# A change to a kernel

A Trainium2 kernel in raw Bass. Each change is traced through the code before it is run; then its result is given, and at the end why.

## The inputs

From the reference program:

~~~python
kernel_name = 'mk_decoder_preln_d2_seqx_r4_00baa5'
~~~

The reference program's inputs, by name, type and shape:

~~~text
x: float32 [2, 1024, 256]
ctx_768: float32 [2, 154, 192]
L0_attn_w_q: float32 [16, 16]
L0_attn_b_q: float32 [16, 16]
L0_attn_phi_q: float32 [16, 16]
L0_attn_w_k: float32 [16, 16]
L0_attn_b_k: float32 [16, 16]
L0_attn_phi_k: float32 [16, 16]
L0_attn_w_v: float32 [16, 16]
L0_attn_b_v: float32 [16, 16]
L0_attn_w_out: float32 [256]
L0_attn_b_out: float32 [256]
L0_xattn_ln1_g: float32 [256]
L0_xattn_ln1_b: float32 [256]
L0_xattn_ln2_g: float32 [192]
L0_xattn_ln2_b: float32 [192]
L0_xattn_Wq: float32 [256, 256]
L0_xattn_bq: float32 [256]
L0_xattn_Wk: float32 [192, 256]
L0_xattn_bk: float32 [256]
L0_xattn_Wv: float32 [192, 256]
L0_xattn_bv: float32 [256]
L0_xattn_Wo: float32 [256, 256]
L0_xattn_bo: float32 [256]
L0_ffn_gate_weight: float32 [8, 256]
L0_ffn_e_score_correction_bias: float32 [8]
L0_ffn_gate_proj: float32 [8, 128, 256]
L0_ffn_up_proj: float32 [8, 128, 256]
L0_ffn_down_proj: float32 [8, 256, 128]
L1_attn_q_w: float32 [256, 256]
L1_attn_q_b: float32 [256]
L1_attn_k_w: float32 [256, 256]
L1_attn_k_b: float32 [256]
L1_attn_v_w: float32 [256, 512]
L1_attn_v_b: float32 [512]
L1_attn_g_w: float32 [256, 512]
L1_attn_g_b: float32 [512]
L1_attn_o_w: float32 [512, 256]
L1_attn_o_b: float32 [256]
L1_xattn_Wq: float32 [256, 512]
L1_xattn_Wk: float32 [192, 512]
L1_xattn_Wv: float32 [192, 512]
L1_xattn_Wo: float32 [512, 256]
L1_xattn_bo: float32 [256]
L1_ffn_k0: bool [512, 1024]
L1_ffn_k1: bool [1024, 1024]
L1_ffn_k2: bool [1024, 256]
L1_ffn_s0: float32 []
L1_ffn_s1: float32 []
L1_ffn_s2: float32 []
~~~

## The kernel

This version passes the check below. Parts that the changes do not touch are left out, as marked.

~~~python
from contextlib import ExitStack
import itertools
import math
import numpy as np
import concourse.bass as bass
from concourse import mybir
from concourse.alu_op_type import AluOpType as ALU
ACT = mybir.ActivationFunctionType
F32 = mybir.dt.float32
F16 = mybir.dt.float16
BF16 = mybir.dt.bfloat16
U8 = mybir.dt.uint8
U32 = mybir.dt.uint32
AX_X = mybir.AxisListType.X
P = 128
B, S, D = 2, 1024, 256
NT = B * S // P
# ... lines 18 to 43 left out
        self.eng, self.sem, self.base, self.seen = eng, sem, 0, 0
# ... lines 45 to 51 left out
        self.before = self.base + self.seen
# ... lines 53 to 56 left out
def wait(eng, sem, n):
    if not (isinstance(n, int) and n <= 0):
        eng.wait_ge(sem, n)
QUADS, SLOTS, EXPS = 8, 9, 12
RING = 24
ROOT2 = math.sqrt(2.0)
QUADS, SLOTS, EXPS = 8, 9, 12
RING = 24
ROOT2 = math.sqrt(2.0)
QUADS, SLOTS, EXPS = 8, 9, 12
RING = 24
ROOT2 = math.sqrt(2.0)
PER_RADIAN = TABLE / (2 * math.pi)
QUADS, SLOTS, EXPS = 8, 9, 12
RING = 24
ROOT2 = math.sqrt(2.0)
PER_RADIAN = TABLE / (2 * math.pi)
QUADS, SLOTS, EXPS = 8, 9, 12
RING = 24
ROOT2 = math.sqrt(2.0)
PER_RADIAN = TABLE / (2 * math.pi)
def table_attention(nc, x, ins, early):
    with ExitStack() as ctx:
        sb = lambda n, s, d=F32: ctx.enter_context(nc.sbuf_tensor(f"t_{n}", s, d))
        signals = ctx.enter_context(Signals(nc))
        sem = lambda n: signals.new(f"t_{n}")
        ps = lambda n, s, d=F32: ctx.enter_context(nc.psum_tensor(f"t_{n}", s, d))
        ident = sb("ident", [P, P])
# ... lines 85 to 93 left out
        pT = sb("pT", [P, RING, 512])
# ... lines 95 to 129 left out
        GROUPS = QUADS // 2
# ... lines 131 to 217 left out
        def _(v):
# ... lines 219 to 226 left out
            def variances(b):
# ... lines 228 to 230 left out
                s0, s1, s2, s3 = (sm[:, k, tiles] for k in range(4))
# ... lines 232 to 235 left out
                v.scalar_tensor_tensor(s3, s1, 1.0 / D, s0, ALU.mult, ALU.add).then_inc(var_ready, 1)
# ... lines 237 to 243 left out
            def normalise(t0, t1, done):
                for t in range(t0, t1):
                    v.tensor_scalar(xn[:, t], x[:, t, :], sm[:, 2, t:t + 1], sm[:, 4, t:t + 1],
                                    ALU.subtract, ALU.mult).then_inc(done, 1)
# ... lines 248 to 328 left out
            def copy_o(g, j):
                v.wait_ge(weighed, SLOTS * g + LAST_SLOT[j] + 1)
# ... lines 331 to 346 left out
            def pre_o(n):
                t0, tiles, c0, wide = place_of(n)
# ... lines 349 to 356 left out
            def post_o(n):
                t0, tiles, c0, wide = place_of(n)
# ... lines 359 to 455 left out
        def _(a):
# ... lines 457 to 493 left out
            def copy_o(g, j):
                a.wait_ge(weighed, SLOTS * g + LAST_SLOT[j] + 1)
                if g:
                    a.wait_ge(ot_turned, 2 * (g - 1) + j + 1)
                a.copy(oT[:, j, :], ot[j][:]).then_inc(ot_copied, 1)
# ... lines 499 to 507 left out
            for h in range(2):
# ... lines 509 to 514 left out
                for c, (w, parts) in enumerate(((cosines, cos_parts), (sines, sin_parts))):
                    a.wait_ge(formed, 2 * h + 1 + c)
                    a.copy(parts[:, :, 0, 512 * h:512 * h + 512], piece(w)).then_inc(rounded, 1)
# ... lines 518 to 634 left out
CTX, CK = 154, 192
# ... lines 636 to 639 left out
class Rows:
    RING = 4
    def __init__(self, nc, ctx, signals, name, x, room):
        sb = lambda n, s, d=F32: ctx.enter_context(nc.sbuf_tensor(f"{name}_{n}", s, d))
        sem = lambda n: signals.new(f"{name}_{n}")
# ... lines 645 to 696 left out
    def high(self, a, n):
        if n % 2 == 0:
            a.wait_ge(self.nm_ready, n // 2 + 1)
        for t in (2 * n, 2 * n + 1):
            wait(a, self.turned, t - self.RING + 1)
            a.activation(self.xh[:, t % self.RING, 0, :], self.x[:, t, :], ACT.Identity, bias=self.sm[:, 0, t:t + 1], scale=self.sm[:, 3, t:t + 1]).then_inc(self.xh_ready, 1)
    def low(self, v, own, n):
# ... lines 704 to 706 left out
        for t in (2 * n, 2 * n + 1):
            v.wait_ge(own.sem, own.base + own.seen - 1 + t % 2)
            v.wait_ge(self.xh_ready, t + 1)
            wait(v, self.turned, t - self.RING + 1)
            v.tensor_tensor(self.xh[:, t % self.RING, 1, :], self.xn[:, t % 2, :], self.xh[:, t % self.RING, 0, :], ALU.subtract).then_inc(self.xn_ready, 1)
# ... lines 712 to 717 left out
    def copy(self, a, t, d):
        a.wait_ge(self.turned, t + 1)
        a.copy(self.tile(t), d.rearrange("p (c k) -> p c k", c=4)).then_inc(self.xT_ready, 1)
QSCALE = (512 // 8) ** -0.5 / WGAIN
class Opening:
    SPANS, FIRST = ((0, 4), (4, 10), (10, NT)), 2
    def __init__(self, signals, x, room):
        sem = lambda n: signals.new(f"op_{n}")
# ... lines 726 to 729 left out
        self.ident = room[:, 1280:1280 + P]
        self.qT = room[:, 1408:2432].rearrange("p (t c k) -> p t c k", t=2, c=4)
# ... lines 732 to 762 left out
    def normalise(self, a, t):
        a.wait_ge(self.nm_ready, 1 + sum(t >= n for n, _ in self.SPANS[1:]))
        wait(a, self.x_turned, t - 1)
        a.activation(self.xn[:, t % 2, :], self.x[:, t, :], ACT.Identity, bias=self.sm[:, 0, t:t + 1], scale=self.sm[:, 3, t:t + 1]).then_inc(self.normed, 1)
# ... lines 767 to 774 left out
    def high(self, a, t, ps):
        a.wait_ge(self.x_turned, t + 1)
        a.copy(self.xT[:, t % 2, 0:2, :], ps[:, 0:D].rearrange("p (c k) -> p c k", c=2)).then_inc(self.x_high, 1)
# ... lines 778 to 780 left out
    def project(self, t_, t, keys, psq):
        if t >= self.FIRST:
            t_.wait_ge(self.q_copied, t)
        t_.wait_ge(self.x_split, t + 1)
        for ec in range(4):
            for c in range(2):
                for px, pw in ((0, 0), (0, 1), (1, 0)):
                    last = t_.matmul(psq[:, P * ec:P * ec + P], keys.wq16[:, pw, c, P * ec:P * ec + P], self.xT[:, t % 2, 2 * px + c, :],
                                     start=(ec + c + px + pw == 0), stop=(c + px == 2), skip_group_check=True)
        last.then_inc(self.q_ready, 1)
    def copy_q(self, a, t, psq):
        a.wait_ge(self.q_ready, t + 1)
        a.mul(self.qT[:, t % 2].rearrange("p c k -> p (c k)"), psq[:], QSCALE).then_inc(self.q_copied, 1)
class Early:
    def __init__(self, nc, ctx, signals):
        sb = lambda n, s, d=F32: ctx.enter_context(nc.sbuf_tensor(f"ce_{n}", s, d))
# ... lines 797 to 822 left out
class Keys:
    NH, SLOTS = 8, 10
# ... lines 825 to 829 left out
        sb = lambda n, s, d=F32: ctx.enter_context(nc.sbuf_tensor(f"ck_{n}", s, d))
        sem = lambda n: signals.new(f"ck_{n}")
        self.kT = sb("kT", [P, 4, B * CTX])
# ... lines 833 to 852 left out
        self.ident = ahead.ident
        self.cT, self.ps = cT, psum
# ... lines 855 to 902 left out
        ps = self.ps[:, i % 2, :]
# ... lines 904 to 920 left out
    def step_high(self, a, i):
        kind, c = self.STEPS[i]
        a.wait_ge(self.prod, i + 1)
        if kind == "k":
            a.mul(self.kT[:, c, :], self.ps[:, i % 2, 0:B * CTX], 1.0 / WGAIN).then_inc(self.k_used, 1)
# ... lines 926 to 934 left out
    def step_product(self, t_, i):
        mm = t_.matmul
        kind, c = self.STEPS[i]
        ps = self.ps[:, i % 2, :]
# ... lines 939 to 971 left out
def single_attention(nc, x, ins, lent, keys, ahead, early, routes):
    SCALE = E1 ** -0.5
    PAIRS, RINGS = NT // 2, 4
    SPANS = ((0, 4), (4, 10), (10, NT))
    CHUNKS = ((0, P), (P, P), (2 * P, B * CTX - 2 * P))
    LO = Keys.LO_ROW
    THREE = ((0, 0), (0, 1), (1, 0))
    with ExitStack() as ctx:
        sb = lambda n, s, d=F32: ctx.enter_context(nc.sbuf_tensor(f"c0_{n}", s, d))
        signals = ctx.enter_context(Signals(nc))
        sem = lambda n: signals.new(f"c0_{n}")
        ps = lambda n, s, d=F32: ctx.enter_context(nc.psum_tensor(f"c0_{n}", s, d))
# ... lines 984 to 998 left out
        mx, rec = sb("mx", [P, 2, 2]), sb("rec", [P, 2, 2, 2])
        pn = sb("pn", [P, 2, 2, 2, P])
        pT = sb("pT", [P, 2, 2, 4, P], F16)
# ... lines 1002 to 1004 left out
        psx, pss, pst, pso, extra = ps("psx", [P, 512]), ps("pss", [P, 2, 512]), ps("pst", [P, 512]), ps("pso", [P, 512]), ps("extra", [P, 512])
        keys.borrow(ahead, early.cT, ps("keys", [P, 2, 512]))
        ident = keys.ident
# ... lines 1008 to 1018 left out
        scored, max_ready, exp_done, rec_ready, p_turned, p_high, p_split = (
            sem(n) for n in ("scored", "max_ready", "exp_done", "rec_ready", "p_turned", "p_high", "p_split"))
        out_ready, x_done = sem("out_ready"), sem("x_done")
# ... lines 1022 to 1032 left out
        def inside(p):
            return 0 <= p < PAIRS
        def two(a):
            return a.rearrange("p (b k) -> p b k", b=B)
        def tokens(k):
            c0, n = CHUNKS[k]
# ... lines 1039 to 1056 left out
        def _(g):
# ... lines 1058 to 1073 left out
            g.memset(pn[:, :, :, 1, :], 0.0).then_inc(made, 1)
# ... lines 1075 to 1087 left out
        def _(v):
# ... lines 1089 to 1129 left out
            def x_low(p):
                if inside(p):
                    v.wait_ge(x_high, p + 1)
                    v.tensor_tensor(xT[:, p % RINGS, 2:4, :], psx[:].rearrange("p (c k) -> p c k", c=2), xT[:, p % RINGS, 0:2, :], ALU.subtract).then_inc(x_split, 1)
            def maxima(p):
                if inside(p):
                    v.wait_ge(scored, p + 1)
                    wait(v, exp_done, p - 1)
                    v.tensor_reduce(mx[:, p % 2, :], two(pss[:, p % 2, 0:2 * CTX]), AX_X, ALU.max, negate=True).then_inc(max_ready, 1)
            def shares(p):
                if inside(p):
                    q = p % 2
                    v.wait_ge(exp_done, p + 1)
# ... lines 1143 to 1145 left out
            def p_low(p):
                if inside(p):
                    q = p % 2
                    v.wait_ge(p_high, p + 1)
                    v.tensor_tensor(pT[:, q, 1].rearrange("p s k -> p (s k)"), pst[:], pT[:, q, 0].rearrange("p s k -> p (s k)"), ALU.subtract).then_inc(p_split, 1)
            def add(p):
                if inside(p):
                    v.wait_ge(out_ready, p + 1)
                    v.wait_ge(rec_ready, p + 1)
                    for i in range(2):
                        t = 2 * p + i
                        last = v.scalar_tensor_tensor(x[:, t, :], pso[:, D * i:D * i + D], rec[:, p % 2, 1, i:i + 1], x[:, t, :], ALU.mult, ALU.add)
                    last.then_inc(x_done, 1)
            def woven(s):
                if s in WEIGH_OUT:
                    vo_low(WEIGH_OUT.index(s))
# ... lines 1162 to 1189 left out
            x_low(0)
# ... lines 1191 to 1204 left out
            v.scalar_tensor_tensor(row[r], extra[r, 0:B * CTX], SCALE, row_high[r], ALU.mult, ALU.subtract).then_inc(row_ready, 1)
            offsets(1)
            x_low(1)
            keys.low_of(v, 2)
            keys.low_of(v, 3)
            for s in STEPS:
# ... lines 1211 to 1213 left out
                p_low(s - 1)
                maxima(s + 1)
                if s >= 0:
                    x_low(s + 2)
# ... lines 1218 to 1243 left out
        def _(a):
# ... lines 1245 to 1247 left out
            def normalise(p):
                if inside(p):
                    a.wait_ge(nm_ready, 1 + sum(2 * p >= t0 for t0, _ in SPANS[1:]))
                    wait(a, x_turned, p - 1)
                    for t in (2 * p, 2 * p + 1):
                        a.activation(xn[:, t % 4, :], x[:, t, :], ACT.Identity, bias=sm[:, 0, t:t + 1], scale=sm[:, 3, t:t + 1]).then_inc(normed, 1)
            def high_x(p):
                if inside(p):
                    a.wait_ge(x_turned, p + 1)
                    wait(a, scored, p - RINGS + 1)
                    a.copy(xT[:, p % RINGS, 0:2, :], psx[:].rearrange("p (c k) -> p c k", c=2)).then_inc(x_high, 1)
# ... lines 1259 to 1264 left out
            def exps(p):
                if inside(p):
                    q = p % 2
                    a.wait_ge(max_ready, p + 1)
                    a.wait_ge(made, 6)
                    wait(a, p_turned, p - 1)
                    wait(a, rec_ready, p - 1)
                    for i in range(2):
                        flat = pn[:, q, i].rearrange("p s k -> p (s k)")
                        last = a.activation(flat[:, 0:CTX], pss[:, q, CTX * i:CTX * i + CTX], ACT.Exp, bias=mx[:, q, i:i + 1], scale=1.0, accum_out=flat[:, CTX:CTX + 1])
                    last.then_inc(exp_done, 1)
            def high_p(p):
                if inside(p):
                    a.wait_ge(p_turned, p + 1)
                    wait(a, out_ready, p - 1)
                    a.copy(pT[:, p % 2, 0].rearrange("p s k -> p (s k)"), pst[:]).then_inc(p_high, 1)
            def woven(s):
                if s in WEIGH_OUT:
                    b = WEIGH_OUT.index(s)
# ... lines 1284 to 1290 left out
            normalise(0)
# ... lines 1292 to 1296 left out
            normalise(1)
# ... lines 1298 to 1305 left out
            a.copy(c16[:, 0, 0, :], full[:, 0, :]).then_inc(c_high, 1)
# ... lines 1307 to 1319 left out
            a.mul(row_high[r], extra[r, 0:B * CTX], SCALE).then_inc(row_hi, 1)
            a.mul(row[0:1], extra[0:1, 0:B * CTX], SCALE).then_inc(row_hi, 1)
            high_x(1)
            normalise(2)
# ... lines 1324 to 1326 left out
            for s in STEPS:
                woven(s)
                exps(s + 1)
# ... lines 1330 to 1332 left out
                high_p(s)
                high_x(s + 3)
                normalise(s + 4)
# ... lines 1336 to 1346 left out
                if s in (7, 8):
                    for t in (2 * s - 14, 2 * s - 13):
                        routes.copy(a, t, TURNED[t % 2])
# ... lines 1350 to 1352 left out
        def _(t_):
            mm = t_.matmul
            def parted(d, pairs):
                todo = [(l[:, pl], r[:, pr]) for l, r in pairs for pl, pr in THREE]
                for n, (l, r) in enumerate(todo):
                    last = mm(d, l, r, start=(n == 0), stop=(n == len(todo) - 1))
                return last
            def turn_x(p):
                if inside(p):
                    t_.wait_ge(normed, 2 * p + 2)
                    wait(t_, x_split, p)
                    for c in range(2):
                        for i in range(2):
                            last = t_.transpose(psx[:, 2 * P * c + P * i:2 * P * c + P * i + P], xn[:, (2 * p + i) % 4, P * c:P * c + P], ident[:])
                    last.then_inc(x_turned, 1)
            def project(n):
                w = wk16 if n < 2 else wv16
                c = n % 2
                if n == 0:
                    t_.wait_ge(c_split, 2)
                    t_.wait_ge(in_split, 4)
                    t_.wait_ge(c_mid, 1)
                    t_.wait_ge(c_ends, 2)
                if n >= 2:
                    t_.wait_ge(in_split, 4)
                    t_.wait_ge(a_split, n - 1)
                parted(KV_BANK[n], [(w[0:r, :, ch, P * c:P * c + P], c16[0:r, :, ch, :]) for ch, r in ((0, P), (1, CK - P))]).then_inc(kv_made, 1)
            def score(p):
                if inside(p):
                    b, q, r = p // (PAIRS // B), p % 2, p % RINGS
                    t_.wait_ge(x_split, p + 1)
                    wait(t_, exp_done, p - 1)
                    for i in range(2):
                        d = pss[:, q, CTX * i:CTX * i + CTX]
                        for c in range(2):
                            for px, pw in THREE:
                                mm(d, xT[:, r, 2 * px + c, P * i:P * i + P], A[:, pw, c, b, :], start=(i + c + px + pw == 0), stop=False, skip_group_check=True)
                        last = mm(d, one16[:], row[:, CTX * b:CTX * b + CTX], start=False, stop=True, skip_group_check=True)
                    last.then_inc(scored, 1)
            def turn_p(p):
                if inside(p):
                    t_.wait_ge(exp_done, p + 1)
                    wait(t_, p_split, p)
                    if p == 0:
                        t_.wait_ge(kv_split, 3)
                    for k in range(4):
                        last = t_.transpose(pst[:, P * k:P * k + P], pn[:, p % 2, k // 2, k % 2, :], ident[:])
                    last.then_inc(p_turned, 1)
            def output(p):
                if inside(p):
                    b, q = p // (PAIRS // B), p % 2
                    t_.wait_ge(p_split, p + 1)
                    wait(t_, x_done, p)
                    if p % (PAIRS // B) == 0:
                        t_.wait_ge(vo_split, b + 1)
                    for i in range(2):
                        for k in range(2):
                            for pa, pw in THREE:
                                last = mm(pso[:, D * i:D * i + D], pT[:, q, pa, 2 * i + k, :], VO[:, pw, b, k, :],
                                          start=(i + k + pa + pw == 0), stop=(k + pa == 2), skip_group_check=True)
                    last.then_inc(out_ready, 1)
            def woven(s):
                if s in WEIGH_OUT:
                    weigh_out(WEIGH_OUT.index(s))
                for i in WOVEN.get(s, ()):
                    keys.step_product(t_, i)
            def weigh_out(b):
# ... lines 1420 to 1428 left out
                for n, (ec, (pv, pw)) in enumerate((ec, pp) for ec in range(2) for pp in THREE):
                    mm(d[:, 0:D], v16[:, pv, ec, CTX * b:CTX * b + P], wo16[:, pw, ec, :], start=(n == 0), stop=(n == 5), skip_group_check=True)
                mm(d[:, D:2 * D], keys.pick, bo16[:], start=False, stop=False, skip_group_check=True)
                for n, (ec, (pv, pw)) in enumerate((ec, pp) for ec in range(2) for pp in THREE):
                    last = mm(d[0:REST, D:2 * D], v16[:, pv, ec, CTX * b + P:CTX * b + CTX], wo16[:, pw, ec, :], start=False, stop=(n == 5), skip_group_check=True)
# ... lines 1434 to 1436 left out
            for k, (c0, n) in enumerate(CHUNKS):
                d, _ = tokens(k)
                t_.transpose(d[:, 0:P], early.cT[:, 0, c0:c0 + n], ident[:])
                last = t_.transpose(d[:, P:CK], early.cT[0:CK - P, 1, c0:c0 + n], ident[0:CK - P, 0:CK - P])
# ... lines 1441 to 1445 left out
            for c, r in ((0, P), (1, CK - P)):
                for k, (c0, n) in enumerate(CHUNKS):
                    last = t_.transpose(back(c)[:, c0:c0 + n], cn[0:n, k, P * c:P * c + r], ident[0:n, 0:n])
# ... lines 1449 to 1452 left out
            for ec in range(2):
                for dc in range(2):
                    last = mm(extra[:, 500 + ec:501 + ec], wq[:, dc, P * ec:P * ec + P], early.gain[:, dc, 1:2], start=(ec + dc == 0), stop=(dc == 1), skip_group_check=True)
            last.then_inc(qb_made, 1)
            project(0)
            project(1)
# ... lines 1459 to 1461 left out
            for c in range(2):
                parted(A_BANK[c], [(wqT16[:, :, ec, P * c:P * c + P], k16[:, :, ec, :]) for ec in range(2)]).then_inc(a_made, 1)
            t_.wait_ge(qb_ready, 1)
            for ec in range(2):
                last = mm(extra[0:LO + 1, 0:B * CTX], qb[:, ec, :], kfull[:, ec, :], start=(ec == 0), stop=(ec == 1))
# ... lines 1467 to 1470 left out
            for s in STEPS:
                score(s + 1)
                output(s - 2)
                if s == -1:
                    project(2)
                    project(3)
                woven(s)
                turn_p(s)
                turn_x(s + 3)
                if s == 7:
                    t_.wait_ge(lent.made, 5)
                    t_.wait_ge(vo_split, 2)
                    t_.wait_ge(x_split, PAIRS)
                if s in (7, 8):
                    for t in (2 * s - 14, 2 * s - 13):
                        routes.turn(t_, t, TURNED[t % 2], lent.id16, t - 1)
                if s == 9:
                    routes.logit(t_, 0, psl)
def headed_attention(nc, x, ins, keys, signs, rows, opening):
    NH, SLOTS = Keys.NH, Keys.SLOTS
# ... lines 1491 to 1497 stand in the diff
        sem = lambda n: signals.new(f"c1_{n}")
        ps = lambda n, s, d=F32: ctx.enter_context(nc.psum_tensor(f"c1_{n}", s, d))
        x_split = opening.x_split
# ... lines 1501 to 1514 stand in the diff
        STEPS = range(-1, NT + 4)
        def inside(t):
# ... lines 1517 to 1526 stand in the diff
            def weigh_rest(t):
# ... lines 1528 to 1534 stand in the diff
            own.link(g.memset(pn[:, :, NH, Keys.ONE_AT:Keys.ONE_AT + 1], 1.0))
            signs.identity(g, own)
            for s in STEPS:
                weigh_rest(s - 1)
                if s == 2:
                    opening.power(g, 2)
                signs.on_gpsimd(g, own, s)
                if s == 1:
                    rows.constants(g)
                if s in (10, 14):
                    rows.power(g, (s - 10) // 4)
        @block.vector
        def _(v):
            own = Tally(v, s_v)
            L = own.link
            def x_low(t):
                if inside(t) and t >= opening.FIRST:
                    opening.low(v, t, psx)
            def maxima(t, j):
                if inside(t):
                    if j == 0:
                        wait(v, exp_done, 3 * (t - 1))
                        v.wait_ge(two_scored, t + 1)
                    else:
# ... lines 1559 to 1565 stand in the diff
                    v.wait_ge(exp_done, 3 * (t + 1))
# ... lines 1567 to 1594 stand in the diff
                if s == 2:
                    opening.statistics(v, own, 2)
                    opening.spread(v, own, 2)
                if s == 4:
                    opening.offsets(v, 2)
                if s in (7, 8):
                    v.wait_ge(x_done, 2 * s - 12)
                    rows.statistics(v, own, 2 * s - 14, 2 * s - 12)
                if s == 9:
                    rows.spread(v, own, 0)
                if s == 11:
                    rows.offsets(v, 0)
                if s in (12, 13):
                    rows.low(v, own, s - 12)
# ... lines 1609 to 1618 left out
        def _(a):
            def normalise(t):
                if inside(t) and t >= opening.FIRST + 2:
                    opening.normalise(a, t)
            def high_x(t):
                if inside(t) and t >= opening.FIRST:
                    a.wait_ge(q_ready, t - 1)
                    opening.high(a, t, psx)
            def copy_q(t):
                if inside(t) and t >= opening.FIRST:
                    wait(a, scored, 2 * (t - 1))
                    wait(a, two_scored, t - 1)
                    opening.copy_q(a, t, psq)
            def exps(t, j):
                if inside(t):
                    q, k = t % 2, FIRST[j]
                    a.wait_ge(max_ready, 3 * t + j + 1)
                    if j == 0:
# ... lines 1637 to 1663 stand in the diff
                if s in (16, 17):
                    rows.high(a, s - 14)
                for t in TURN_AT.get(s, ()):
                    rows.copy(a, t, ROW_BANKS[t % 2])
        @block.tensor
        def _(t_):
            mm = t_.matmul
            three = ((0, 0), (0, 1), (1, 0))
            def turn_x(t):
                if inside(t) and t >= opening.FIRST:
                    opening.turn(t_, t, psx)
            def project(t):
                if inside(t) and t >= opening.FIRST:
                    opening.project(t_, t, keys, psq)
            def score(t):
                if inside(t):
# ... lines 1680 to 1726 stand in the diff
                    if t % 2:
                        t_.wait_ge(q_copied, NT)
                    rows.turn(t_, t, ROW_BANKS[t % 2], signs.id16, t - 1)
NE = 8
WSCALE = 64.0
NBLK, BT = 4, 512
class Lent:
    def __init__(self, nc, ctx, signals):
        sb = lambda n, s, d=F32: ctx.enter_context(nc.sbuf_tensor(f"gw_{n}", s, d))
        self.raw = sb("raw", [P, 3, 2048])
        self.parts = [sb(n, [P, 2, 2048], F16) for n in ("gate", "up", "down")]
        self.landed = [signals.new(f"gw_landed{j}") for j in range(3)]
        self.high_done, self.low_done = signals.new("gw_high_done"), signals.new("gw_low_done")
        self.id16 = sb("id16", [P, P], F16)
        self.limit, self.after = sb("limit", [P, NE]), sb("after", [P, NE, NE])
# ... lines 1742 to 1777 left out
class Routes(Rows):
    def __init__(self, nc, ctx, signals, x, room):
        super().__init__(nc, ctx, signals, "mr", x, room)
        sb = lambda n, s, d=F32: ctx.enter_context(nc.sbuf_tensor(f"mr_{n}", s, d))
        sem = lambda n: signals.new(f"mr_{n}")
# ... lines 1783 to 1785 left out
        self.s, self.sc = sb("s", [P, NT, NE]), sb("sc", [P, TPB, NE])
        self.grp, self.cnt4, self.cnt8, self.den = sb("grp", [P, TPB, 4]), sb("cnt4", [P, TPB, 4]), sb("cnt8", [P, TPB, NE]), sb("den", [P, TPB])
        self.gt, self.below = sb("gt", [P, TPB, NE, NE]), sb("below", [P, TPB, NE])
        self.cw16 = sb("cw16", [P, NT, 2, NE], F16)
# ... lines 1790 to 1807 left out
    def copy_weights(self, a, b, psw, lent):
        a.wait_ge(self.cw_turned, b + 1)
        a.copy(lent.cwT[0:2 * NE, BT * b:BT * b + BT], psw).then_inc(self.cwT_ready, 1)
# ... lines 1811 to 1826 left out
    def among(self, v, own, vals, n, top, lent):
# ... lines 1828 to 1833 left out
        own.mark(v.tensor_reduce(top, above, AX_X, ALU.add))
        L(v.tensor_reduce(below, above.rearrange("p t i j -> p t j i"), AX_X, ALU.add))
# ... lines 1836 to 1847 left out
    def choice(self, v, own, b, lent):
# ... lines 1849 to 1852 left out
        L(v.tensor_reduce(den[:], s, AX_X, ALU.add))
# ... lines 1854 to 1858 left out
def experts(nc, x, ins, lent, ahead, routes):
    with ExitStack() as ctx:
        sb = lambda n, s, d=F32: ctx.enter_context(nc.sbuf_tensor(f"m_{n}", s, d))
        signals = ctx.enter_context(Signals(nc))
        sem = lambda n: signals.new(f"m_{n}")
        ps = lambda n, s, d=F32: ctx.enter_context(nc.psum_tensor(f"m_{n}", s, d))
# ... lines 1865 to 1877 left out
        psx = shared.bitcast(F16)[:, 512:1024]
# ... lines 1879 to 1902 left out
        def _(v):
# ... lines 1904 to 1918 left out
            def add(b):
                v.wait_ge(down, (b + 1) * NE)
                for j in range(4):
                    ins_ = v.scalar_tensor_tensor(x[:, 4 * b + j, :], acc[:, j, :], 1.0 / WSCALE, x[:, 4 * b + j, :], ALU.mult, ALU.add)
                ins_.then_inc(added, 1)
# ... lines 1924 to 1928 left out
            for n in range(NBLK * NE):
# ... lines 1930 to 1935 left out
                if b + 1 < NBLK:
# ... lines 1937 to 1940 left out
                    if e in TILES_AT:
                        routes.low(v, own, 2 * (b + 1) + TILES_AT.index(e))
# ... lines 1943 to 1950 left out
        def _(a):
# ... lines 1952 to 1958 left out
            def high(n):
# ... lines 1960 to 1962 left out
                a.copy(hp[:, n % 3, 0, :], h[:, n % 2, :]).then_inc(hi_done, 1)
            gate(0)
            routes.copy_weights(a, 0, psw, lent)
            for n in range(1, NBLK * NE):
# ... lines 1967 to 1969 left out
                if b + 1 < NBLK:
                    t = TPB * (b + 1)
                    if e == TILES_AT[0]:
                        routes.high(a, 2 * b + 2)
                        routes.copy(a, t, psx)
                    if e == TILES_AT[1]:
                        routes.high(a, 2 * b + 3)
                        routes.copy(a, t + 1, psx)
                        routes.copy(a, t + 2, psx)
                    if e == LOGITS_AT:
                        routes.copy(a, t + 3, psx)
# ... lines 1981 to 1986 left out
        def _(t_):
            mm = t_.matmul
            t_.wait_ge(lent.made, 5)
            def gate_up(n):
                b, e, k = n // NE, n % NE, n % 2
                for w, d, s in ((gw, psg[:, k, :], g_ready), (uw, psu[:, k, :], u_ready)):
                    if n >= 2:
                        t_.wait_ge(silu_done if w is gw else h_ready, n - 1)
                    for c in range(2):
                        for px, pw in ((0, 0), (0, 1), (1, 0)):
                            last = mm(d, w[:, pw, 1024 * c + P * e:1024 * c + P * e + P], routes.block(b)[:, 2 * px + c, :],
# ... lines 1998 to 2006 left out
                mm(psc[:, 0, :], pick[:, e, :], cwT[:, BT * b:BT * b + BT], start=True, stop=True).then_inc(u_ready, 1)
            def project(n):
                b, e, k = n // NE, n % NE, n % 3
                t_.wait_ge(parts_done, n + 1)
                if n == 0:
                    t_.wait_ge(lent.low_done, 6)
                if e == 0 and b:
                    t_.wait_ge(added, b)
                for j in range(4):
                    for ph_, pw in ((0, 0), (0, 1), (1, 0)):
                        last = mm(acc[:, j, :], hp[:, k, ph_, P * j:P * j + P], dw[:, pw, D * e:D * e + D],
                                  start=(e == 0 and j % 2 == 0 and ph_ + pw == 0), stop=(e == NE - 1 and ph_ == 1), skip_group_check=True)
                last.then_inc(down, 1)
# ... lines 2020 to 2022 left out
            for n in range(2, NBLK * NE + 2):
# ... lines 2024 to 2027 left out
                if b + 1 < NBLK:
                    if e == TILES_AT[1]:
                        routes.turn(t_, t + 1, psx, id16, t + 1)
                    if e == LOGITS_AT:
                        routes.turn(t_, t + 3, psx, id16, t + 3)
                project(n - 2)
                if b + 1 < NBLK:
                    if e in TILES_AT:
                        routes.turn(t_, t + 2 * TILES_AT.index(e), psx, id16, t + 2 * TILES_AT.index(e))
# ... lines 2037 to 2040 left out
                if (b, e) == (NBLK - 1, 0):
                    t_.wait_ge(routes.xT_ready, NT)
# ... lines 2043 to 2045 left out
VC = VD + 1
# ... lines 2047 to 2068 left out
class Ahead:
    SPANS = ((0, 4), (4, 12), (12, NT))
# ... lines 2071 to 2073 left out
        sb = lambda n, s, d=F32: ctx.enter_context(nc.sbuf_tensor(f"ra_{n}", s, d))
        sem = lambda n: signals.new(f"ra_{n}")
# ... lines 2076 to 2079 left out
        self.ident = sb("ident", [P, P])
# ... lines 2081 to 2100 left out
        self.last = room[:, 4096:4096 + 1536]
# ... lines 2102 to 2172 left out
    def high(self, a, t, ps):
        a.wait_ge(self.turned, t + 1)
        a.copy(self.xT[:, 0:2, P * t:P * t + P], ps[:, 0:2 * P].rearrange("p (c k) -> p c k", c=2)).then_inc(self.high_done, 1)
# ... lines 2176 to 2189 left out
    def high_two(self, a, t, ps):
        a.wait_ge(self.turned, t + 2)
        a.copy(self.two(0, t), ps.rearrange("p (i c k) -> p i c k", i=2, c=2)).then_inc(self.high_done, 2)
# ... lines 2193 to 2215 left out
    def rotated_high_first(self, a, ps):
        parts, heads = self.parts_first(ps)
        a.wait_ge(self.rot_done, 1)
        a.copy(parts[:, :, :, 0:KD], heads).then_inc(self.rot_high, 1)
# ... lines 2220 to 2312 left out
def retention(nc, x, ins, ahead, opening, keys):
    with ExitStack() as ctx:
        sb = lambda n, s, d=F32: ctx.enter_context(nc.sbuf_tensor(f"r_{n}", s, d))
        signals = ctx.enter_context(Signals(nc))
        sem = lambda n: signals.new(f"r_{n}")
        ps = lambda n, s, d=F32: ctx.enter_context(nc.psum_tensor(f"r_{n}", s, d))
        psq, psv = ps("psq", [P, 512]), ps("psv", [P, 512])
        ptr = ps("ptr", [P, 512])
        pss = ps("pss", [P, 2, 512])
        pso = ps("pso", [P, 2, 512])
# ... lines 2323 to 2350 left out
        def inside(t):
            return 0 <= t < NT
        def turned_parts(t):
            return rot[:, t % ROTS] if t else ahead.rot0
        def upto(eng, s, n):
            if n > 0:
                eng.wait_ge(s, min(n, NT))
        STEPS = range(-2, NT + 3)
        FIRST = 4
# ... lines 2360 to 2417 left out
        def _(v):
# ... lines 2419 to 2433 left out
            def x_low(t):
                if inside(t) and t >= FIRST:
                    ahead.low(v, t, psq)
# ... lines 2437 to 2449 left out
            def centre(t):
                if inside(t):
# ... lines 2452 to 2457 left out
                    v.tensor_reduce(sm[:, q, 1, :], sq[:], AX_X, ALU.add).then_inc(sq_used, 1)
            def rotate(t):
                if inside(t) and t:
# ... lines 2461 to 2471 left out
                    v.tensor_tensor(psq[:], psq[:], rb[:], ALU.add).then_inc(rot_done, 1)
# ... lines 2473 to 2490 left out
            def add(t):
                if inside(t):
                    v.wait_ge(o_ready, t + 1)
                    v.scalar_tensor_tensor(x[:, t, :], psd[:, 256:512], 1.0 / GAIN, x[:, t, :], ALU.mult, ALU.add).then_inc(x_added, 1)
# ... lines 2495 to 2524 left out
        def _(a):
            def squares(t):
                if inside(t):
# ... lines 2528 to 2531 left out
                    a.copy(cen[:, q].rearrange("p (a h) d -> p a h d", a=2), heads[:, :, :, 0:VD]).then_inc(cen_done, 1)
                    wait(a, sq_used, t)
                    a.activation(sq[:].rearrange("p (a h) d -> p a h d", a=2), heads, ACT.Square, scale=VD ** -0.5).then_inc(sq_done, 1)
            def high(t, j):
                if inside(t):
# ... lines 2537 to 2539 left out
                    a.copy(att[:, t % 2, 0, 2 * j:2 * j + 2].rearrange("p h g m -> p (h g m)"), pss[:].rearrange("p j m -> p (j m)")).then_inc(hi_done, 1)
            def copy_turned(t, n, turned, done):
                if inside(t):
# ... lines 2543 to 2546 left out
                    a.copy(qkT[:, t % 2, which].rearrange("p a g m -> p (a g m)"), ptr16[:, 0:wide]).then_inc(done, 1)
            def rotated_high(t):
                if inside(t) and t:
# ... lines 2550 to 2552 left out
                    a.copy(turned_parts(t)[:, 0:2, :, 0:KD], psq[:].rearrange("p (a h d) -> p a h d", a=2, h=HR)).then_inc(rot_high, 1)
# ... lines 2554 to 2569 left out
            def z_high(t):
                if inside(t):
                    a.wait_ge(z_turned, t + 1)
                    wait(a, o_ready, t - 1)
                    a.copy(zT[:, t % 2, 0].rearrange("p c m -> p (c m)"), ptr[:]).then_inc(zhi_done, 1)
# ... lines 2575 to 2610 left out
        def _(t_):
            mm = t_.matmul
            t_.wait_ge(ahead.made, 3)
            def score(t, half):
                if inside(t):
                    q = t % 2
                    if half == 0:
                        t_.wait_ge(k_copied, t + 1)
                        wait(t_, lo_done, 2 * t)
                    else:
                        t_.wait_ge(lo_done, 2 * t + 1)
                    for g in range(4):
                        for j in range(2):
                            h = 2 * half + j
                            r = slice(32 * h, 32 * h + 32)
                            mm(pss[:, j, P * g:P * g + P], qkT[r, q, 1, g, :], qkT[r, q, 0, g, :], start=(g == 0), stop=False, skip_group_check=True)
                        for j in range(2):
                            h = 2 * half + j
                            r = slice(32 * h, 32 * h + 32)
                            last = mm(pss[:, j, P * g:P * g + P], qkT[r, q, 2, g, :], qkT[r, q, 0, g, :], start=False, stop=True, skip_group_check=True)
                    last.then_inc(scored, 1)
            def weigh(t):
                if inside(t):
# ... lines 2634 to 2640 left out
                    for g in range(4):
                        bank, c0 = g // 2, 4 * VC * (g % 2)
# ... lines 2643 to 2651 left out
            def project(t, d, c0, done):
                todo = [(xT[:, 2 * px + c, P * t:P * t + P], w16[:, pw, c, c0:c0 + 512]) for c in range(2) for px, pw in ((0, 0), (0, 1), (1, 0))]
                for i, (l, r) in enumerate(todo):
                    last = mm(d, l, r, start=(i == 0), stop=(i == len(todo) - 1))
                last.then_inc(done, 1)
# ... lines 2657 to 2671 left out
            def output(t):
                if inside(t):
                    q = t % 2
                    if t == 0:
                        t_.wait_ge(ahead.o_split, 1)
                        t_.wait_ge(ahead.b_ready, 1)
                    t_.wait_ge(z_split, t + 1)
                    wait(t_, x_added, t)
                    upto(t_, kept_state, t + 3)
                    todo = [(zT[:, q, pz, c, :], wo16[:, pw, c, :]) for c in range(4) for pz, pw in ((0, 0), (0, 1), (1, 0))]
                    todo += [(one16[:], b16[:, 0:D])]
                    for i, (l, r) in enumerate(todo):
                        last = mm(psd[:, 256:512], l, r, start=(i == 0), stop=(i == len(todo) - 1), skip_group_check=True)
                    last.then_inc(o_ready, 1)
# ... lines 2686 to 2725 left out
            for s in STEPS:
# ... lines 2727 to 2742 left out
                if s == NT:
                    t_.wait_ge(rot_low, NT)
                    t_.wait_ge(lo_done, 2 * NT)
# ... lines 2746 to 2753 left out
        sb = lambda n, s, d=F32: ctx.enter_context(nc.sbuf_tensor(f"fs_{n}", s, d))
        sem = lambda n: signals.new(f"fs_{n}")
# ... lines 2756 to 2804 left out
        to, left, right, op = todo[n]
# ... lines 2806 to 2815 left out
def signed_ffn(nc, x, ins, out, signs, rows, keys, room):
    with ExitStack() as ctx:
        sb = lambda n, s, d=F32: ctx.enter_context(nc.sbuf_tensor(f"f_{n}", s, d))
        signals = ctx.enter_context(Signals(nc))
        sem = lambda n: signals.new(f"f_{n}")
        ps = lambda n, s, d=F32: ctx.enter_context(nc.psum_tensor(f"f_{n}", s, d))
# ... lines 2822 to 2840 left out
        acc, psx = ps("acc", [P, 2, D]), ps("psx", [P, 2, 512], F16)
# ... lines 2842 to 2850 left out
        CHUNKS = (0, 4, 1, 5, 2, 6, 3, 7)
# ... lines 2852 to 2857 left out
        def raw_parts(b, i):
            n, bank = CHUNKS[i], tile_bank(b, i)
# ... lines 2860 to 2900 left out
        def _(v):
# ... lines 2902 to 2940 left out
            def add(b, j, bank):
                for t in (TPB * b + j, TPB * b + j + 1):
                    v.wait_ge(summed, TPB * b + j + 2)
                    v.scalar_tensor_tensor(x[:, t, :], bank[:, t % 2, :], signs.sign[:, 5:6], x[:, t, :], ALU.mult, ALU.add).then_inc(added, 1)
# ... lines 2945 to 3005 left out
        def _(a):
# ... lines 3007 to 3015 left out
            def token_high(b, i, j):
# ... lines 3017 to 3022 left out
                a.copy(tm[:, b % 2, 0, i, j], hf[i][j]).then_inc(t_high, 1)
# ... lines 3024 to 3027 left out
            def keep(u, done, into, freed, kept):
                a.wait_ge(done, u + 1)
                wait(a, freed, u - 1)
                a.copy(into[u % 2], halves(z[u % 2])).then_inc(kept, 1)
# ... lines 3032 to 3099 left out
        def _(t_):
            mm = t_.matmul
            def tile(b, i):
                n, bank = CHUNKS[i], tile_bank(b, i)
# ... lines 3104 to 3168 left out
            def sums(b, j, bank):
                if j % 2 == 0:
                    wait(t_, added, TPB * b + (j if bank is acc else 0))
# ... lines 3172 to 3261 left out
def laid_out(a):
    flat = lambda n, *axes: np.ascontiguousarray(a[n].transpose(*axes))
# ... lines 3264 to 3274 left out
    for to, n in (("gateT", "gate_proj"), ("upT", "up_proj"), ("downT", "down_proj")):
# ... lines 3276 to 3291 left out
~~~

## The check

Each version is built for the chip and then run in the instruction-level simulator with its race detector on. The run must end, and the outputs must be finite and agree with the reference within bounds. A version can fail by a data race, a semaphore race, a deadlock, NaN or inf, wrong values, a read of memory that it has not written, or a refusal by the build. The simulator fills memory that was never written with NaN and refuses most reads of bytes that still belong to an earlier tile. The race detector takes semaphore waits and drains, with what follows from them, as order. Queue order serves between TensorE's matmuls and transposes, except in the row-tile case below; on another engine it does not order a compute instruction's write after an earlier compute instruction's read, whatever the distance. It also counts as data races, when nothing orders them, two engines on one PSUM bank and 32-partition quadrant, reads included; two matmuls from different row tiles of one tiling mode into one bank and quadrant; and two Pool instructions in which different Q7 cores both read or both write the same 16 partitions, the cores being counted from each operand's start partition. A wait on an engine's compute instruction covers its earlier compute instructions. Most reads of SBUF or PSUM bytes last written under another tensor's name are refused, padding included.

## Change 1, to the kernel above

~~~diff
--- before.py
+++ after.py
@@ -1491,7 +1491,8 @@
     BANKS = ((0, 2, 4), (1, 3, 5), (6, 7))
     ORDER = (6, 1, 0, 3, 2, 7, 4, 5)
     FIRST = (2, 0, 1)
-    GROUPS = ((1, 4, 8), (0, 0, 4), (0, 8, 10))
+    RING, LAST = 5, NT - 1
+    GROUPS = ((3, 4, 8), (4, 0, 4), (0, 8, 10))
     with ExitStack() as ctx:
         sb = lambda n, s, d=F32: ctx.enter_context(nc.sbuf_tensor(f"c1_{n}", s, d))
         signals = ctx.enter_context(Signals(nc))
@@ -1501,14 +1502,15 @@
         qT, q_ready, q_copied = opening.qT, opening.q_ready, opening.q_copied
         mx, tot = sb("mx", [P, 2, 9]), sb("tot", [P, 2, 2, NH])
         pt, pn = sb("pt", [P, 2, NH, CTX]), sb("pn", [P, 2, SLOTS, P])
-        pT = sb("pT", [P, 2, 2, SLOTS, P], F16)
+        ph, pT = sb("ph", [P, 2, 2, SLOTS, P], F16), sb("pT", [P, 2, 2, SLOTS, P], F16)
         ident = opening.ident
-        psx, psq, pss, pst, pso = ps("psx", [P, 512]), ps("psq", [P, 512]), ps("pss", [P, 3, 512]), ps("pst", [P, 2, 512]), ps("pso", [P, 512])
+        psx, psq, pss, pso = ps("psx", [P, 512]), ps("psq", [P, 512]), ps("pss", [P, RING, 512]), ps("pso", [P, 512])
         s_v, s_g = sem("s_v"), sem("s_g")
         max_ready, exp_done = sem("max_ready"), sem("exp_done")
         six_scored, two_scored, scored = sem("six_scored"), sem("two_scored"), sem("scored")
         total_ready, main_weighed, rest_weighed, p_turned, p_high, p_split = (
             sem(n) for n in ("total_ready", "main_weighed", "rest_weighed", "p_turned", "p_high", "p_split"))
+        parted_high, parted, p_landed = sem("parted_high"), sem("parted"), [sem(f"p_landed{q}") for q in range(2)]
         out_ready, x_done = sem("out_ready"), sem("x_done")
         TURN_AT = {NT - 2: (0,), NT - 1: (1, 2), NT: (3,)}
         ROW_BANKS = (psx.bitcast(F16)[:, 512:1024], psq.bitcast(F16)[:, 0:512])
@@ -1517,10 +1519,16 @@
             return 0 <= t < NT
         def flat(a):
             return a.rearrange("p s k -> p (s k)")
+        def bank(t, k):
+            return (3 * t + FIRST.index(k)) % RING
         block = ctx.enter_context(nc.Block())
         @block.sync
         def _(sp):
             signs.load(sp, ins)
+            for t in range(LAST):
+                sp.wait_ge(parted, t + 1)
+                wait(sp, out_ready, t - 1)
+                sp.dma_start(pT[:, t % 2].rearrange("p a s k -> p (a s) k"), ph[:, t % 2].rearrange("p a s k -> p (a s k)"), transpose=True).then_inc(p_landed[t % 2], 16)
         @block.gpsimd
         def _(g):
             own = Tally(g, s_g)
@@ -1528,7 +1536,7 @@
                 if inside(t):
                     q = t % 2
                     g.wait_ge(total_ready, t + 1)
-                    wait(g, p_turned, 3 * (t - 1))
+                    wait(g, parted, t - 1)
                     rest = pn[:, q, NH:SLOTS, :].rearrange("p g (h k) -> p (g h) k", k=32)[:, :, 0:REST]
                     g.tensor_tensor(rest, pt[:, q, :, P:CTX], tot[:, q, 1, :].unsqueeze(2).broadcast_to((P, NH, REST)), ALU.mult).then_inc(rest_weighed, 1)
             own.link(g.memset(pn[:, :, NH:SLOTS, :], 0.0))
@@ -1559,7 +1567,7 @@
                         v.wait_ge(scored, 2 * t + 2)
                     k = FIRST[j]
                     n = len(BANKS[k])
-                    v.tensor_reduce(mx[:, t % 2, 3 * k:3 * k + n], pss[:, k, 0:n * CTX].rearrange("p (h k) -> p h k", k=CTX), AX_X, ALU.max, negate=True).then_inc(max_ready, 1)
+                    v.tensor_reduce(mx[:, t % 2, 3 * k:3 * k + n], pss[:, bank(t, k), 0:n * CTX].rearrange("p (h k) -> p h k", k=CTX), AX_X, ALU.max, negate=True).then_inc(max_ready, 1)
             def weigh(t):
                 if inside(t):
                     q = t % 2
@@ -1567,28 +1575,32 @@
                     wait(v, rest_weighed, t - 1)
                     v.reciprocal(tot[:, q, 1, :], tot[:, q, 0, :]).then_inc(total_ready, 1)
                     v.wait_ge(total_ready, t + 1)
-                    wait(v, p_turned, 3 * (t - 1))
+                    wait(v, parted, t - 1)
                     v.tensor_tensor(pn[:, q, 0:NH, :], pt[:, q, :, 0:P], tot[:, q, 1, :].unsqueeze(2).broadcast_to((P, NH, P)), ALU.mult).then_inc(main_weighed, 1)
+            def part_low(t):
+                if inside(t) and t < LAST:
+                    q = t % 2
+                    v.wait_ge(parted_high, t + 1)
+                    v.tensor_tensor(flat(ph[:, q, 1]), flat(pn[:, q]), flat(ph[:, q, 0]), ALU.subtract).then_inc(parted, 1)
             def p_low(t, j):
-                if inside(t):
-                    q = t % 2
-                    bank, a, b = GROUPS[j]
-                    v.wait_ge(p_high, 3 * t + j + 1)
-                    v.tensor_tensor(flat(pT[:, q, 1, a:b, :]), pst[:, bank, 0:P * (b - a)], flat(pT[:, q, 0, a:b, :]), ALU.subtract).then_inc(p_split, 1)
+                if t == LAST:
+                    b, s0, s1 = GROUPS[j]
+                    v.wait_ge(p_high, j + 1)
+                    v.tensor_tensor(flat(pT[:, t % 2, 1, s0:s1, :]), pss[:, b, 0:P * (s1 - s0)], flat(pT[:, t % 2, 0, s0:s1, :]), ALU.subtract).then_inc(p_split, 1)
             def add(t):
                 if inside(t):
                     v.wait_ge(out_ready, t + 1)
                     v.scalar_tensor_tensor(x[:, t, :], pso[:, 0:D], 1.0 / XSCALE, x[:, t, :], ALU.mult, ALU.add).then_inc(x_done, 1)
             for s in STEPS:
-                x_low(s + 1)
-                p_low(s - 2, 1)
+                maxima(s, 0)
                 weigh(s - 1)
-                add(s - 3)
-                p_low(s - 2, 2)
-                maxima(s, 0)
                 maxima(s, 1)
-                p_low(s - 1, 0)
                 maxima(s, 2)
+                x_low(s + 2)
+                part_low(s - 1)
+                add(s - 4)
+                for j in range(3):
+                    p_low(s - 1, j)
                 if s == 0:
                     signs.scales(v)
                 signs.on_vector(v, s - 1)
@@ -1637,27 +1649,33 @@
                         wait(a, main_weighed, t - 1)
                         wait(a, rest_weighed, t - 1)
                     for n, h in enumerate(BANKS[k]):
-                        last = a.activation(pt[:, q, h, :], pss[:, k, n * CTX:n * CTX + CTX], ACT.Exp,
+                        last = a.activation(pt[:, q, h, :], pss[:, bank(t, k), n * CTX:n * CTX + CTX], ACT.Exp,
                                             bias=mx[:, q, 3 * k + n:3 * k + n + 1], scale=1.0, accum_out=tot[:, q, 0, h:h + 1])
                     last.then_inc(exp_done, 1)
+            def part_high(t):
+                if inside(t) and t < LAST:
+                    q = t % 2
+                    a.wait_ge(main_weighed, t + 1)
+                    a.wait_ge(rest_weighed, t + 1)
+                    wait(a, p_landed[q], 16 * (t // 2))
+                    a.copy(flat(ph[:, q, 0]), flat(pn[:, q])).then_inc(parted_high, 1)
             def high_p(t, j):
-                if inside(t):
-                    q = t % 2
-                    bank, b0, b1 = GROUPS[j]
-                    a.wait_ge(p_turned, 3 * t + j + 1)
+                if t == LAST:
+                    b, s0, s1 = GROUPS[j]
+                    a.wait_ge(p_turned, j + 1)
                     if j == 0:
                         wait(a, out_ready, t - 1)
-                    a.copy(flat(pT[:, q, 0, b0:b1, :]), pst[:, bank, 0:P * (b1 - b0)]).then_inc(p_high, 1)
+                    a.copy(flat(pT[:, t % 2, 0, s0:s1, :]), pss[:, b, 0:P * (s1 - s0)]).then_inc(p_high, 1)
             for s in STEPS:
+                exps(s, 0)
                 high_x(s + 2)
-                high_p(s - 2, 2)
-                normalise(s + 4)
-                high_p(s - 1, 0)
-                exps(s, 0)
-                high_p(s - 1, 1)
+                part_high(s - 1)
+                for j in range(3):
+                    high_p(s - 1, j)
                 exps(s, 1)
                 exps(s, 2)
-                copy_q(s + 1)
+                normalise(s + 4)
+                copy_q(s + 2)
                 signs.on_scalar(a, s)
                 if s in (11, 12):
                     rows.high(a, s - 11)
@@ -1680,47 +1698,45 @@
                     b, q = t // TB, t % 2
                     t_.wait_ge(q_copied, t + 1)
                     for n, h in enumerate(ORDER):
-                        if n == 0:
-                            wait(t_, exp_done, 3 * t)
+                        k, c0 = next((k, CTX * hs.index(h)) for k, hs in enumerate(BANKS) if h in hs)
+                        if n < 3:
+                            wait(t_, exp_done, 3 * t + FIRST.index(k) - RING + 1)
                         if h == 7:
                             t_.wait_ge(six_scored, t + 1)
-                        k, c0 = next((k, CTX * hs.index(h)) for k, hs in enumerate(BANKS) if h in hs)
                         r = slice(64 * (h % 2), 64 * (h % 2) + 64)
-                        last = mm(pss[:, k, c0:c0 + CTX], qT[r, q, h // 2, :], keys.kT[r, h // 2, CTX * b:CTX * b + CTX],
+                        last = mm(pss[:, bank(t, k), c0:c0 + CTX], qT[r, q, h // 2, :], keys.kT[r, h // 2, CTX * b:CTX * b + CTX],
                                   start=(c0 == 0), stop=True, skip_group_check=True)
                         if h in (4, 5, 6, 7):
                             last.then_inc({6: six_scored, 7: two_scored}.get(h, scored), 1)
             def turn_p(t, j):
-                if inside(t):
-                    bank, a, b = GROUPS[j]
+                if t == LAST:
+                    b, s0, s1 = GROUPS[j]
                     if j == 0:
                         t_.wait_ge(main_weighed, t + 1)
-                        wait(t_, p_split, 3 * (t - 1) + 1 if t else 0)
-                    if j == 1:
-                        wait(t_, p_split, 3 * t)
                     if j == 2:
                         t_.wait_ge(rest_weighed, t + 1)
-                        t_.wait_ge(p_split, 3 * t + 2)
-                    for k in range(a, b):
-                        last = t_.transpose(pst[:, bank, P * (k - a):P * (k - a) + P], pn[:, t % 2, k, :], ident)
+                    for k in range(s0, s1):
+                        last = t_.transpose(pss[:, b, P * (k - s0):P * (k - s0) + P], pn[:, t % 2, k, :], ident)
                     last.then_inc(p_turned, 1)
             def output(t):
                 if inside(t):
                     b, q = t // TB, t % 2
-                    t_.wait_ge(p_split, 3 * (t + 1))
+                    if t < LAST:
+                        t_.wait_ge(p_landed[q], 16 * (t // 2 + 1))
+                    else:
+                        t_.wait_ge(p_split, 3)
                     wait(t_, x_done, t)
                     todo = [(pT[:, q, pa, k, :], keys.VO[:, pw, b, k, :]) for k in range(SLOTS) for pa, pw in three]
                     for n, (l, r) in enumerate(todo):
                         last = mm(pso[:, 0:D], l, r, start=(n == 0), stop=(n == len(todo) - 1))
                     last.then_inc(out_ready, 1)
             for s in STEPS:
-                turn_p(s - 1, 0)
-                turn_p(s - 1, 1)
-                project(s + 1)
-                output(s - 2)
+                score(s + 1)
+                project(s + 2)
                 turn_x(s + 3)
-                turn_p(s - 1, 2)
-                score(s + 1)
+                for j in range(3):
+                    turn_p(s - 1, j)
+                output(s - 3)
                 for t in TURN_AT.get(s, ()):
                     t_.wait_ge(signs.made, 1)
                     t_.wait_ge(x_split, NT)
~~~

### Trace

**1. Hunks in order.**
- `RING, LAST = 5, NT - 1`; `GROUPS` becomes `((3, 4, 8), (4, 0, 4), (0, 8, 10))`.
- New fp16 tile `ph`; `pst` removed; `pss` grows from 3 to 5 banks; new semaphores `parted_high`, `parted`, `p_landed[0..1]`; new `bank(t, k)`.
- SP gains 15 transposing DMAs, `ph` to `pT`.
- Pool and Vector guard `pn` with `parted` instead of `p_turned`.
- Vector: `maxima` uses the ring; `part_low` is new; `p_low` runs for tile 15 only; the loop is reordered and `add` moves to `s - 4`.
- Scalar: `exps` uses the ring; `part_high` is new; `high_p` runs for tile 15 only; the loop is reordered.
- TensorE: `score` uses the ring; `turn_p` runs for tile 15 only; `output` moves to `s - 3`.

**2. Space.** PSUM: psx 1 + psq 1 + pss 5 + pso 1 = 8 banks, exactly the eight that exist. In SBUF `ph` adds 2·2·10·128·2 = 10240 bytes per partition. The other tiles and rooms are left out, so no total can be formed.

**3. Ring of score banks.** Position 3t + `FIRST.index(k)` uses that number mod 5. Does the wait cover the previous user, five positions back? `ORDER` begins 6, 1, 0, so k = 2, 1, 0 with indices 0, 2, 1, and the first three matmuls touch each bank once. The waits are exp_done ≥ 3t−4, 3t−2, 3t−3.
- t=0: all non-positive.
- t=1: positions 3, 5, 4; only bank 0 (position 5) is reused, waiting exp_done 1, which is exp position 0.
- t=15: positions 45, 47, 46 wait 41, 43, 42, covering 40, 42, 41.

Each exp waited on its maximum, which waited on the scores, so both readers and the old write are ordered. `start=(c0 == 0)` falls on heads 6, 1 and 0, each first in its bank.

**4. Row tiles.** Banks k=0 and k=1 hold only even or only odd heads. Bank k=2 mixes 6 (rows 0) and 7 (rows 64), and `t_.wait_ge(six_scored, t + 1)` stays ahead of head 7. Bank reuse by the other parity passes through the exp wait of step 3.

**5. `pn` reuse.** Does `wait(v, parted, t - 1)` cover both new readers? `parted` reaching t−1 means `part_low(t-2)` completed; it waited on `parted_high`, so Scalar's copy also finished. Pool uses the same wait. `part_high` waits on `main_weighed` and `rest_weighed`; the second also covers the Pool memsets of slots 8 and 9. Vector reads its own `pn` write only after the round trip through `parted_high`.

**6. `ph` reuse.** `wait(a, p_landed[q], 16 * (t // 2))`: t=2 waits 16 (DMA 0), t=3 waits 16 on the other semaphore (DMA 1), t=14 waits 112 (DMA 12, seventh on q=0). The old `part_low` read preceded that DMA through `parted`. `part_low(t)` overwrites half 1 after `parted_high`, hence after the same landing.

**7. `pT` and the landing counts.** DMA t waits `out_ready` ≥ t−1, so `output(t-2)` has read its half. `output(t)` waits 16·(t//2+1): t=0 gives 16, t=13 gives 112 (DMAs 1, 3, …, 13), t=14 gives 128. Could two DMAs share a semaphore in flight, the mixing the Trainium skill's DMA page warns of? DMA t+2 needs `parted` t+3, reached only after Scalar saw `p_landed[q]` for DMA t. It also needs `output(t)` finished, so that reader's wait cannot be met by a later DMA.

**8. The transpose itself.** Source `[128, 2560]` fp16, destination `[128, 20, 128]` fp16; block j = (a, s) must become `pT[k, a, s, token]` from `ph[token, a, s, k]`, which is what the replaced PE transposes produced per slot. The skill's DMA page asks for HWDGE, 2-byte data, an SBUF destination and a partition count in multiples of 16; all hold. All printed transposes sit on SP, one stream. Whether the builder takes this blocked three-dimensional destination in that order is not settled by printed lines.

**9. Tile 15.** `turn_p(15, 0)` waits main_weighed 16, hence exp_done 48. Banks 3 and 4 were last used by positions 43 and 44, bank 0 by 45; all exps are over. `high_p(15, 0)` waits out_ready 14, so `output(13)`, the last reader of `pT` half 1, is done. Groups cover slots 4–7, 0–3 and 8–9, all ten. `p_low` reads a bank only after Scalar's copy of it; TensorE is then in another bank. Counts `j + 1` and `p_split` 3 match one tile's three increments.

**10. Deadlock, middle step s.**
- TensorE `score(s+1)` needs at most exp_done 3s+1, `exps(s, 0)`, first on Scalar; that needs `maxima(s, 0)`, first on Vector, fed by step s−1.
- `project(s+2)` needs x_split s+3: Vector `x_low(s+2)` after three maxima already scored; it needs Scalar `high_x(s+2)`, fed by `turn_x(s+2)` of step s−1 and `project(s)` of s−2.
- `part_high(s-1)` needs `weigh(s-1)`, whose exps ended in step s−1, and DMA s−3, which needs `output(s-5)` from step s−2.
- `output(s-3)` needs `add(s-4)`, Vector step s, whose `out_ready` came from step s−1.
- `copy_q(s+2)` needs `project(s+2)`, in the same step, with nothing of Scalar behind it.

No cycle.

**11. First and last trips.** At s=−1 only `score(0)` and `turn_x(2)` act; q rows 0 and 1 and normalised tiles 2 and 3 come from earlier, as `FIRST` and `FIRST + 2` imply. At s=0 `project(2)` waits q_copied 2, and `copy_q(2)` waits scored 2 and two_scored 1. At s=16 TensorE runs `turn_p(15)` then `output(13)`, needing `add(12)`; Vector does that add before `p_low`, so Scalar's out_ready 14 arrives. `output(15)` falls at 18 and `add(15)` at 19, the last value of `range(-1, NT + 4)`.

**12. Delayed adds and row turns.** Statistics wait x_done 2 at s=7 and 4 at s=8; by then adds 0–3 and 0–4 are issued. Row turns start at s=14, with x_split NT and, for psq, q_copied NT awaited; both come from step 13. Statistics in the omitted Vector lines cannot be traced. Whether `signs.load` blocks SP before the DMAs is unseen too.

**13. `qT` and `psx`.** `copy_q(t)` still waits for both score semaphores of t−2, and `high_x` for `project(t-2)`; the earlier placement leaves those waits in force.

**14. Weighing.** No printed line yields a fault. The riskiest new access is the DMA's write of `pT[:, t % 2]`, closed by `wait(sp, out_ready, t - 1)` before it and `p_landed[q]` after it. The residue is builder acceptance of the transpose form and 10 KiB of SBUF. The forecast is a pass.

Verdict before the run: it passes the check (chance of passing: 77 in 100).

### Result

The version passed the check. It also gave the right result on a Trainium2 chip.

## Why change 1 passed

A near version failed with a semaphore race:

~~~text
SemaphoreRace: Activation (I-12852) waits for semaphore $163 c1_p_landed >= 16, which can be met by SP (I-12198) (incremented it to 16) and also by SP (I-12200) (incremented it to 32): on hardware the wait may pass after either.
~~~

From that version to this one:

~~~diff
--- before.py
+++ after.py
@@ -1511,5 +1511,5 @@
         total_ready, main_weighed, rest_weighed, p_turned, p_high, p_split = (
             sem(n) for n in ("total_ready", "main_weighed", "rest_weighed", "p_turned", "p_high", "p_split"))
-        parted_high, parted, p_landed = sem("parted_high"), sem("parted"), sem("p_landed")
+        parted_high, parted, p_landed = sem("parted_high"), sem("parted"), [sem(f"p_landed{q}") for q in range(2)]
         out_ready, x_done = sem("out_ready"), sem("x_done")
         TURN_AT = {NT - 2: (0,), NT - 1: (1, 2), NT: (3,)}
@@ -1529,5 +1529,5 @@
                 sp.wait_ge(parted, t + 1)
                 wait(sp, out_ready, t - 1)
-                sp.dma_start(pT[:, t % 2].rearrange("p a s k -> p (a s) k"), ph[:, t % 2].rearrange("p a s k -> p (a s k)"), transpose=True).then_inc(p_landed, 16)
+                sp.dma_start(pT[:, t % 2].rearrange("p a s k -> p (a s) k"), ph[:, t % 2].rearrange("p a s k -> p (a s k)"), transpose=True).then_inc(p_landed[t % 2], 16)
         @block.gpsimd
         def _(g):
@@ -1595,6 +1595,4 @@
                 maxima(s, 0)
                 weigh(s - 1)
-                for j in range(3):
-                    p_low(s - 1, j)
                 maxima(s, 1)
                 maxima(s, 2)
@@ -1602,4 +1600,6 @@
                 part_low(s - 1)
                 add(s - 4)
+                for j in range(3):
+                    p_low(s - 1, j)
                 if s == 0:
                     signs.scales(v)
@@ -1658,5 +1658,5 @@
                     a.wait_ge(main_weighed, t + 1)
                     a.wait_ge(rest_weighed, t + 1)
-                    wait(a, p_landed, 16 * (t - 1))
+                    wait(a, p_landed[q], 16 * (t // 2))
                     a.copy(flat(ph[:, q, 0]), flat(pn[:, q])).then_inc(parted_high, 1)
             def high_p(t, j):
@@ -1723,5 +1723,5 @@
                     b, q = t // TB, t % 2
                     if t < LAST:
-                        t_.wait_ge(p_landed, 16 * (t + 1))
+                        t_.wait_ge(p_landed[q], 16 * (t // 2 + 1))
                     else:
                         t_.wait_ge(p_split, 3)
~~~

The handover most easily broken is `ph` to `pT`. Scalar must not overwrite `ph[:, q, 0]`, nor TensorE read `pT`, before the right DMA has landed. The near version counted every DMA on one `p_landed`. The message fits `wait(a, p_landed, 16 * (t - 1))` at t = 2, asking for 16 while SP's increments to 16 and to 32 could both meet it; likely these are DMAs 0 and 1, since DMA 1 needs only `parted` 2, not DMA 0's landing. The message reports that hazard, and the Trainium skill's DMA page gives the rule: one semaphore per in-flight slot, because a later DMA's increments can fill an earlier one's count.

Here `p_landed[t % 2]` splits the count by slot. DMA t + 2 needs `parted` t + 3, which needs `part_high(t + 2)`, which waited 16·(t // 2 + 1) on that same semaphore, so one slot never has two DMAs in flight.

The moved `p_low` matters too. At s = 16 `output(13)` needs `add(12)`, and `high_p(15, 0)` needs `out_ready` 14. With `p_low` ahead of `add(s - 4)`, as in the near version, Vector would wait for ever (from the code, not run).

The trace in hindsight. The forecast was right. Step 7 decided it: it asked whether two DMAs could share a semaphore in flight and closed that with `parted` t + 3. Step 6 (16, 16, 112) and step 11 (`add(12)` before `p_low`) close the other handovers. Step 8 left builder acceptance of the blocked destination open, step 2 could form no SBUF total, and step 12 could not see the omitted Vector lines or `signs.load`; the passing run and the right result on the chip settle these for this version.

To carry over. When PE transposes are replaced by a double-buffered stream of DMAs that can be in flight together, check that each buffer slot has its own completion semaphore and that the next DMA on it cannot issue before a wait on the previous landing. Then check, on the last tile, that no in-order queue waits ahead of the instruction that frees that wait.
